# A change to a kernel

A Trainium2 kernel in raw Bass. Each change is traced through the code before it is run; then its result is given, and at the end why.

## The inputs

From the reference program:

~~~python
kernel_name = 'mk_vit_tower_cls_d2_tok_img1024_r4_1eea21'
~~~

The reference program's inputs, by name, type and shape:

~~~text
x: float32 [16, 3, 96, 96]
cls_tok: float32 [1, 1, 256]
L0_tok_ln1_w: float32 [768]
L0_tok_W: float32 [256, 768]
L0_tok_ln2_w: float32 [256]
L0_attn_qw: float16 [256, 256]
L0_attn_kw: float16 [256, 256]
L0_attn_vw: float16 [256, 256]
L0_attn_ow: float16 [256, 256]
L0_ffn_gate_w: float32 [16, 256]
L0_ffn_Wg: float32 [16, 1024, 256]
L0_ffn_Wu: float32 [16, 1024, 256]
L0_ffn_Wd: float32 [16, 256, 1024]
L0_ffn_Sg: float32 [512, 256]
L0_ffn_Su: float32 [512, 256]
L0_ffn_Sd: float32 [256, 512]
L1_attn_norm_in_g: float32 [256]
L1_attn_norm_in_b: float32 [256]
L1_attn_Wqkv: float32 [6, 768, 256]
L1_attn_bqkv: float32 [6, 768]
L1_attn_Wo: float32 [6, 256, 256]
L1_attn_bo: float32 [6, 256]
L1_attn_ln1_g: float32 [6, 256]
L1_attn_ln1_b: float32 [6, 256]
L1_attn_ln2_g: float32 [6, 256]
L1_attn_ln2_b: float32 [6, 256]
L1_attn_W1: float32 [6, 1024, 256]
L1_attn_b1: float32 [6, 1024]
L1_attn_W2: float32 [6, 256, 1024]
L1_attn_b2: float32 [6, 256]
L1_ffn_w_gate: float32 [704, 256]
L1_ffn_w_up: float32 [704, 256]
L1_ffn_w_down: float32 [256, 704]
~~~

## The kernel

This version passes the check below. Parts that the changes do not touch are left out, as marked.

~~~python
from contextlib import ExitStack
import numpy as np
import concourse.bass as bass
from concourse import mybir
from concourse.alu_op_type import AluOpType as ALU
F32 = mybir.dt.float32
F16 = mybir.dt.float16
BF16 = mybir.dt.bfloat16
I32 = mybir.dt.int32
F32R = mybir.dt.float32r
ACT = mybir.ActivationFunctionType
AX = mybir.AxisListType
P = 128
B, T, PT_TOK, D = 16, 37, 36, 256
NH, HD = 16, 16
C = D // P
# ... lines 17 to 27 left out
LAYERS, HID = 6, 1024
FM = HID // P
E, CAP = 16, 74
# ... lines 31 to 34 left out
NT = 5
NPAD = NT * P
FI = 704
FC = 6
LOW_COLS = 256
FTAIL = FI - (FC - 1) * P
# ... lines 41 to 70 left out
LN_FINAL = LN_LAYER0 + 2 * LAYERS
# ... lines 72 to 105 left out
PER_ROUND = {"r": 16, "w": 4, "q": 4, "k": 4, "v": 8, "s": 8, "t": 8, "o": 8, "p": 4, "f1": 16, "f2": 4}
# ... lines 107 to 109 left out
        self.bank = {j: (n + shift) % RING for n, j in enumerate(jobs)}
        self.before = {j: jobs[n - RING] if n >= RING else None for n, j in enumerate(jobs)}
def build(nc, a):
# ... lines 113 to 116 left out
    with ExitStack() as ctx:
        def sb(name, shape, dt=F32):
            return ctx.enter_context(nc.sbuf_tensor(name, shape, dt))
        def sem(name):
            return ctx.enter_context(nc.semaphore(name))
# ... lines 122 to 136 left out
        assert R_BASE + 4 * (2 * EM * D + EM * CAP) <= here()
        const = sb("const", [P, CONST_W])
        param = sb("param", [P, PARAM_W])
        lvec = sb("lvec", [P, LAYERS, LVEC_W])
        kbias = sb("kbias", [P, C * JH])
        vec = sb("vec", [P, 3 * C + FM])
        resid = sb("resid", [P, LAYERS, 2 * C])
# ... lines 144 to 171 left out
        def cut(at, n):
            assert at + n <= ARENA_N, (at, n)
            return arena[:, at:at + n], at + n
        at = 0
        v_, at = cut(at, 2 * C * HB * QROWS)
        Qe = v_.rearrange("p (h c b s q) -> p h c b s q", h=2, c=C, b=HB, s=JH)
        v_, at = cut(at, 2 * C * HB * KROWS)
        Ke = v_.rearrange("p (h c b g k) -> p h c b g k", h=2, c=C, b=HB, g=JH)
        TURNED_AT = at + HB * D
        v_, at = cut(at, B * D)
        Ve = v_.rearrange("p (b v) -> p b v", b=B)
        v_, at = cut(at, PSLOTS * SCOLS)
        Pr = v_.rearrange("p (s g k) -> p s g k", s=PSLOTS, k=KEYS)
        v_, at = cut(at, PSLOTS * C * QROWS)
        PTr = v_.rearrange("p (s c q) -> p s c q", s=PSLOTS, c=C)
        v_, at = cut(at, C * HB * KROWS)
        VT = v_.rearrange("p (c b g k) -> p c b g k", c=C, b=HB, g=JH)
        ATT_N = at
        v_, at = cut(at, FM * NHALF)
# ... lines 191 to 197 left out
        assert at + W1_N + W2_N + FM * NHALF <= ARENA_N
# ... lines 199 to 207 left out
        at = 0
# ... lines 209 to 211 left out
        v_, at = cut(at, PC * 2 * PATCH_COLS)
        patches = v_.rearrange("p (c h t) -> p c h t", c=PC, h=2)
        v_, at = cut(at, 2 * PC * NP_HALF)
        CNp = v_.rearrange("p (h c t) -> p h c t", h=2, c=PC)
        v_, at = cut(at, 2 * PC * NP_HALF)
        SQp = v_.rearrange("p (h c t) -> p h c t", h=2, c=PC)
        v_, at = cut(at, PC * D)
        Wt = v_.rearrange("p (c n) -> p c n", c=PC)
        QW_N = 2 * FC * D + 2 * FI
        assert ARENA_BASE == HF_BASE + 4 * FM * NHALF
# ... lines 222 to 226 left out
        at = QW_N - FM * NHALF
# ... lines 228 to 235 left out
        v_, at = cut(at, C * E * CAP)
# ... lines 237 to 240 left out
        v_, at = cut(at, OH_RING * OH_N)
# ... lines 242 to 244 left out
        v_, at = cut(at, NT * D)
# ... lines 246 to 251 left out
        v_, at = cut(at, EM * CAP)
        GE = v_
        v_, at = cut(at, EM * CAP)
# ... lines 255 to 259 left out
        v_, at = cut(at, 2 * D + N)
        v_, at = cut(at, N)
        SW = v_
        v_, at = cut(at, 1)
        wslot = v_
        v_, at = cut(at, NPAD)
        scoreT = v_
        v_, at = cut(at, NPAD)
        posn = v_
        v_, at = cut(at, 3 * NT * E)
        lg = v_.rearrange("p (i t e) -> p i t e", i=3, t=NT)
        v_, at = cut(at, 4 * NT + 8)
# ... lines 272 to 277 left out
        FW_N = 2 * C * FI + FC * D
        turned_, _ = cut(TURNED_AT, FW_N)
        def fp4_views(v_):
            return (v_[:, 0:2 * C * FI].rearrange("p (g c n) -> p g c n", g=2, c=C),
                    v_[:, 2 * C * FI:FW_N].rearrange("p (m n) -> p m n", m=FC))
        Wgu_turned, Wd_turned = fp4_views(turned_)
        fp4_store = nc.dram_tensor("fp4_weights", (P, FW_N), F32, kind="Internal").ap()
        at = 0
        v_, at = cut(at, FW_N)
        fp4_loaded = v_
        Wgu, Wd = fp4_views(v_)
        v_, at = cut(at, C * NPAD)
        XQ = v_.rearrange("p (c t) -> p c t", c=C)
        SG_N = 4
        v_, at = cut(at, SG_N * FHALF)
        SG = v_.rearrange("p (i n) -> p i n", i=SG_N)
        v_, at = cut(at, NT * FI)
        HT = v_.rearrange("p (i n) -> p i n", i=NT)
        v_, at = cut(at, FC * NPAD)
        HQ = v_.rearrange("p (m t) -> p m t", m=FC)
        QS = 48
        v_, at = cut(at, 4 * 2 * QS)
        qsmall = v_.rearrange("p (i k b) -> p i k b", i=4, k=2)
        assert at <= ATT_N
        XT = LW[:, 0:NT * D]
        qtmp = LW[:, NT * D:NT * D + FI]
        assert NT * D + FI <= WQKV_N + WO_N
        X_GROUPS = ((0, 2), (2, 3), (3, 5))
        x_chunks = [XT[:, lo * D:hi * D] for lo, hi in X_GROUPS]
        QCHUNK = [x_chunks[0], HT[:, 0, :], x_chunks[1], x_chunks[2]] + [HT[:, t, :] for t in range(1, NT - 1)]
# ... lines 308 to 313 stand in the diff
        bank = [ctx.enter_context(nc.psum_tensor(f"bank{i}", [P, 512], F32)) for i in range(8)]
        LNB = [bank[6], bank[7]]
        ld_patch2, patch_sum, patch_squared = sem("ld_patch2"), sem("patch_sum"), sem("patch_squared")
        ld_param, ld_gate, patch_stats_ready = sem("ld_param"), sem("ld_gate"), sem("patch_stats")
        mean_squared, eps_var_ready = sem("mean_squared"), sem("eps_var_ready")
        tok_w_scaled, patch_mean, o_last = sem("tok_w_scaled"), sem("patch_mean"), sem("o_last")
        mean_copied = sem("mean_copied")
        x0_scaled, xh0_ready, rope_read = sem("x0_scaled"), sem("xh0_ready"), sem("rope_read")
# ... lines 322 to 330 left out
        filled = {k: sem(f"{k}_psum") for k in PER_ROUND}
        ln_mean, ln_centred, ln_squared, ln_var = (sem(n) for n in ("ln_mean", "ln_centred", "ln_squared", "ln_var"))
# ... lines 333 to 344 left out
        sh_psum, sh_gelu, sh_mul = sem("sh_psum"), sem("sh_gelu"), sem("sh_mul")
        g_psum, u_psum, g_gelu, hh_ready = (sem(n) for n in ("g_psum", "u_psum", "g_gelu", "hh_ready"))
        wd_high, wd_low, hh_high, hh_low = (sem(n) for n in ("wd_high", "wd_low", "hh_high", "hh_low"))
        d_psum, eot_ready, sw_ready, scat_done = (sem(n) for n in ("d_psum", "eot_ready", "sw_ready", "scat_done"))
        sw_full, eot_split = sem("sw_full"), sem("eot_split")
        ut_lead, ut_split = sem("ut_lead"), sem("ut_split")
        h_added, xt_psum, xt_out, xq_psum, xq_out = (
            sem(n) for n in ("h_added", "xt_psum", "xt_out", "xq_psum", "xq_out"))
# ... lines 353 to 358 stand in the diff
        x_affine, xh_ready, hl_ready = sem("x_affine"), sem("xh_ready"), sem("hl_ready")
        hl_ready_pool = sem("hl_ready_pool")
        wh_ready = {n: sem(f"{n}_high") for n in ("qkv", "w1", "w2")}
        wl_ready = {n: sem(f"{n}_low") for n in ("qkv", "w1", "w2")}
        ln_sum, ln_sqsum = sem("ln_sum"), sem("ln_sqsum")
        released = {"r": rope_read, "w": w_ready, "q": q_ready, "k": k_ready, "v": v_ready, "s": s_shifted, "t": pt_ready, "o": o_ready,
                    "p": proj_added, "f1": gelu_ready, "f2": ffn_added}
        def nth(kind, i, r):
            return r * PER_ROUND[kind] + (i + 1)
        def nth_enc(kind, i, r):
            return (r - 1) * PER_ROUND[kind] + (i + 1)
        def ln_count(seq, h):
            if isinstance(seq, tuple):
                last = isinstance(seq[0], int) and seq[0] == LAYERS - 1 and seq[1] == 1 and h == 1
# ... lines 373 to 376 left out
        def mean_count(seq, h):
            if seq is LN_ATT0:
                return h + 1
            if isinstance(seq, tuple):
                last = isinstance(seq[0], int) and seq[0] == LAYERS - 1 and seq[1] == 1 and h == 1
# ... lines 382 to 426 left out
        def three(wname, k, cols, xh, xl):
            _, wh, wl, _ = SPLIT[wname]
            return [(wh[:, k, cols], xh), (wl[:, k, cols], xh), (wh[:, k, cols], xl)]
        def stream_pairs(wname, cols, h):
            parts = [three(wname, kc, cols, XH[:, h, kc, :], XL[:, h, kc, :]) for kc in range(C)]
# ... lines 432 to 444 left out
        def skipped(l, h, which):
            return 1 if isinstance(l, int) and l == LAYERS - 1 and (h, which) == (1, 0) else 0
# ... lines 447 to 450 left out
        TURN_GROUPS = [(g, m) for g in range(2) for m in range(0, FC, 2)] + [(2, m) for m in range(0, FC, 2)]
# ... lines 452 to 457 left out
        def _(sp):
# ... lines 459 to 467 left out
            sp.wait_ge(filled["p"], nth("p", 3, 0))
# ... lines 469 to 485 left out
            for k, name in enumerate(("fg", "fu")):
                view = QW[:, k * FC * D:(k + 1) * FC * D].rearrange("p (m n) -> p m n", m=FC)
                sp.dma_start(view[:, 0:FC - 1, :], a[name][0:(FC - 1) * P, :].rearrange("(m p) n -> p m n", p=P)
                             ).then_inc(ld_fp4, 16)
                sp.dma_start(view[0:FTAIL, FC - 1, :], a[name][(FC - 1) * P:FI, :]).then_inc(ld_fp4, 16)
            sp.dma_start(QW[:, 2 * FC * D:QW_N].rearrange("p (m n) -> p m n", m=2),
# ... lines 492 to 512 left out
            def move_turned(to, back, s):
                tail = 2 * C * FI + (FC - 1) * D
                sp.dma_start(to[:, 0:tail], back[:, 0:tail]).then_inc(s, 16)
                sp.dma_start(to[0:FTAIL, tail:FW_N], back[0:FTAIL, tail:FW_N]).then_inc(s, 16)
            sp.wait_ge(w_turned_out, len(TURN_GROUPS))
            move_turned(fp4_store, turned_, fp4_stored)
            with sp.Fori(1, LAYERS) as l:
                sp.wait_ge(filled["v"], nth("v", 7, l))
                load_layer(l)
                sp.wait_ge(filled["p"], nth("p", 3, l))
                load_rest(l, "wo", LW_AT["wo"], WO_N, ld_wo)
                sp.wait_ge(filled["f1"], nth_enc("f1", 15, l))
                load_rest(l, "w1", LW_AT["w1"], W1_N, ld_w1)
                sp.wait_ge(filled["f2"], nth_enc("f2", 3, l))
                load_rest(l, "w2", LW_AT["w2"], W2_N, ld_w2)
            sp.wait_ge(fp4_stored, 32)
            sp.wait_ge(filled["s"], nth("s", 7, LAYERS))
# ... lines 530 to 536 left out
        def _(pe):
            ident = cst("ident")
            mm = nc.tensor.matmul
            def ln_mean_of(seq, h, ones):
                nch, nt, _, _ = ln_geometry(seq)
                if isinstance(seq, tuple):
                    last = mm(LNB[h][:, 0:nt], ones[:, :], RSUM[:, :], start=True, stop=True)
                else:
                    src = ln_source(seq, h)
                    for c in range(nch):
                        last = mm(ln_bank(seq, h)[:, 0:nt], ones[:, :], src[:, c, :], start=(c == 0), stop=(c == nch - 1))
                last.then_inc(ln_mean, 1)
            def ln_var_of(seq, h, ones):
# ... lines 550 to 555 left out
                for t, (t0, _) in enumerate(var_tiles(nt)):
                    for c in range(nch):
                        last = mm(ln_bank(seq, h)[:, VAR_AT + t:VAR_AT + t + 1], sq[:, h, c, t0:t0 + P], ones[:, 0:1],
# ... lines 559 to 567 left out
            def free_bank(r, plan, key, needs=None):
                prev = plan.before[key]
                if prev is not None:
                    if needs is not None and needs[0] == prev[0]:
                        needs = (needs[0], max(needs[1], prev[1]))
                    elif prev[0] not in ("f1", "f2") and key[0] not in ("f1", "f2"):
                        pe.wait_ge(released[prev[0]], nth(prev[0], prev[1], r))
# ... lines 575 to 578 left out
            def count_in(plan, job, r, key):
# ... lines 580 to 584 left out
                return (nth_enc if job[0] == "f1" else nth)(job[0], job[1], r)
            def products(o, pairs):
                for i, (w, x) in enumerate(pairs):
                    last = mm(o, w, x, start=(i == 0), stop=(i == len(pairs) - 1))
                return last
            def two_products(r, plan, keys, pairs, high_count, low_count):
                for part in range(2):
                    for key, all_pairs in zip(keys, pairs):
                        o = bank_of(plan, key)[:, 0:NHALF]
                        if part == 0:
                            free_bank(r, plan, key)
                        for i in (range(2 * C) if part == 0 else range(2 * C, 3 * C)):
                            if key is keys[0] and part == 0 and i % 2 == 0:
# ... lines 598 to 600 left out
                            last = mm(o, *all_pairs[i], start=(i == 0), stop=(i == 3 * C - 1))
                        if part == 1:
                            last.then_inc(filled[key[0]], 1)
# ... lines 604 to 606 left out
            def turn_v(r, plan, h, which=range(4)):
                for i in which:
# ... lines 609 to 615 left out
                    last.then_inc(filled["v"], 1)
            def scores(r, plan, p):
# ... lines 618 to 620 left out
                if 2 * p % HB == 0:
                    pe.wait_ge(q_ready, nth("q", 2 * h + 1, r))
                    pe.wait_ge(k_ready, nth("k", 2 * h + 1, r))
                o = bank_of(plan, key)
                m0 = P + (0 if plan.first else KROWS)
                mm(o[0:QROWS, 0:2 * SCOLS], amask[:, 0:QROWS],
                   amask[:, m0:m0 + KROWS].unsqueeze(1).to_broadcast([P, 2 * C, KROWS]), start=True, stop=False,
                   skip_group_check=True)
                for i in range(2):
                    bb = (2 * p + i) % HB
                    for c in range(C):
                        col = i * SCOLS + c * KROWS
                        last = mm(o[0:QROWS, col:col + KROWS], Qe[:, h, c, bb].rearrange("p s q -> p (s q)"),
                                  Ke[:, at_half(plan, h), c, bb].rearrange("p g k -> p (g k)"), start=False, stop=True,
                                  skip_group_check=True)
                last.then_inc(filled["s"], 1)
            def transpose_probs(r, plan, p):
                key = ("t", p)
                free_bank(r, plan, key)
                pe.wait_ge(p_ready, nth("t", p, r))
# ... lines 641 to 648 left out
                last.then_inc(filled["t"], 1)
            def values(r, plan, g4, chunks=range(C)):
                h = g4 // 2
                for c in chunks:
                    key = ("o", 2 * g4 + c)
                    free_bank(r, plan, key, ("t", 2 * g4 + 1))
                    if c == 0:
                        pe.wait_ge(v_ready, nth("v", 4 * h + 3, r))
                    o = bank_of(plan, key)
                    for i in range(4):
                        b = 4 * g4 + i
                        last = mm(o[:, i * QROWS:(i + 1) * QROWS],
                                  Ve[0:KROWS, at_half(plan, h) * HB + b % HB, c * P:(c + 1) * P],
                                  PTr[0:KROWS, b % PSLOTS, c, :], start=True, stop=True)
                    last.then_inc(filled["o"], 1)
            def project_out(r, plan, h, w_out):
                for kc in range(C):
                    for c in range(C):
# ... lines 667 to 669 left out
                        elif c == 0:
                            if plan.first and h == 1:
                                pe.wait_ge(o_last, 1)
                            else:
                                pe.wait_ge(o_ready, nth("o", 4 * h + 3, r))
                        o = bank_of(plan, key)
                        last = mm(o[:, 0:NHALF], w_out[:, kc, c * P:(c + 1) * P], OB[:, h, kc, :],
                                  start=(kc == 0), stop=(kc == C - 1))
                        if kc == C - 1:
                            last.then_inc(filled["p"], 1)
            pe.wait_ge(setup_done, 1)
            def tokens(h, c, lo, hi):
                o = bank[2 * h + c]
                for kc in range(lo, hi):
# ... lines 684 to 687 left out
                    last = mm(o[:, 0:PATCH_COLS], Wt[:, kc, c * P:(c + 1) * P], patches[:, kc, h, :],
# ... lines 689 to 691 left out
            def patch_stats(h):
                pe.wait_ge(patch_sum, 2 * h + 2)
                for k, at in ((0, MU_AT), (1, EX_AT)):
                    for t, (t0, _) in enumerate(var_tiles(NP_HALF)):
                        last = mm(bank[5][:, at + t:at + t + 1], R[:, h, k, t0:t0 + P], ones_p[:, 0:1],
                                  start=True, stop=True)
                last.then_inc(patch_stats_ready, 1)
            def patch_mean_of(h):
                pe.wait_ge(patch_sum, 2 * h + 1)
                mm(LNB[h][:, 0:NP_HALF], ones_p[:, :], R[:, h, 0, 0:NP_HALF], start=True, stop=True
# ... lines 702 to 721 left out
            def block0_products(key, g, c, h, first):
                free_bank(0, BLOCK0, key)
                o = bank_of(BLOCK0, key)[:, 0:NHALF]
                for part in (XH, XL):
                    for kc in range(C):
                        if first and part is XH:
# ... lines 728 to 730 left out
                        last = mm(o, W0R[:, kc, g, c * P:(c + 1) * P], part[:, h, kc, :],
                                  start=(part is XH and kc == 0), stop=(part is XL and kc == C - 1))
                last.then_inc(filled[key[0]], 1)
# ... lines 734 to 784 left out
            def mark(ins, name=None):
                done[0] += 1
                ins.then_inc(moe_pe, 1)
                if name:
                    assert MOE_PE[name] == done[0], (name, done[0])
            def gate_logits(t):
                for kc in range(C):
                    last = mm(bank[0][:, t * E:(t + 1) * E], U[:, kc, t * P:(t + 1) * P], gate_w[:, kc, :],
# ... lines 793 to 823 left out
            for i in range(2 * SM_):
# ... lines 825 to 830 left out
                for g in range(2):
                    for kc in range(C):
                        last = mm(bank[2 * g + i % 2][:, 0:NHALF], Ws_gu[:, g, kc, m * P:(m + 1) * P],
# ... lines 834 to 838 left out
            def shared_down(kc):
                for c, t0, n, bk, col, opens in ACC:
                    last = mm(bank[bk][:, col:col + n], Ws_d[:, kc, c * P:(c + 1) * P], HS[:, kc, t0:t0 + n],
# ... lines 842 to 852 left out
            for q in range(4):
                pe.wait_ge(moe_dve, MOE_DVE[f"onehot{q}"])
                for c in range(C):
# ... lines 856 to 858 left out
                    for t in range(NT):
                        for part in (UT_H, UT_L):
                            last = mm(bank[i % 4][:, 0:4 * CAP], part[:, t, c * P:(c + 1) * P],
                                      OH[:, q % OH_RING, t, :, :].rearrange("p e s -> p (e s)"),
                                      start=(t == 0 and part is UT_H), stop=(t == NT - 1 and part is UT_L))
                    mark(last, f"xg{i}")
            pe.wait_ge(moe_act, MOE_ACT["xg7"])
            def expert_up(e, s, u):
# ... lines 867 to 870 left out
                for half in range(2):
                    o = bank[2 * u + half]
                    for m in range(4):
                        for kc in range(C):
                            mi = 4 * half + m
                            last = mm(o[:, m * CAP:(m + 1) * CAP], w[:, kc, mi * P:(mi + 1) * P],
# ... lines 877 to 891 left out
            def expert_down(e, s):
# ... lines 893 to 896 left out
                for m in range(EM):
# ... lines 898 to 900 left out
                    for i, (hid_part, w_part) in enumerate(parts):
                        last = mm(bank[4][0:CAP, 0:D], hid_part, w_part,
                                  start=(m == 0 and i == 0), stop=(m == EM - 1 and i == 2))
                last.then_inc(d_psum, 1)
            def expert_scatter(e):
                pe.wait_ge(eot_split, idx(e) + 1)
                pe.wait_ge(sw_ready, idx(e) + 1)
                for c, t0, n, bk, col, opens in ACC:
                    for part in (EOT_H, EOT_L):
                        last = mm(bank[bk][:, col:col + n], part[0:CAP, c * P:(c + 1) * P], SHOT[0:CAP, t0:t0 + n],
# ... lines 911 to 928 left out
            def turn_weights(lo, hi):
                for k in range(lo, hi):
# ... lines 931 to 934 left out
                    for j in range(2):
                        m = m0 + j
                        rows = P if m < FC - 1 else FTAIL
                        for c in range(C):
                            if g < 2:
                                at = (g * FC + m) * D + c * P
                                last = nc.tensor.transpose(o[:, c * 2 * P + j * P:c * 2 * P + j * P + rows],
                                                           QW[0:rows, at:at + P], ident[0:rows, 0:rows])
                            else:
                                at = 2 * FC * D + c * FI + m * P
                                last = nc.tensor.transpose(o[0:rows, j * D + c * P:j * D + (c + 1) * P],
                                                           QW[:, at:at + rows], ident)
# ... lines 947 to 964 left out
                pe.wait_ge(ln_normed, normed_count(LN_FINAL, 0 if i == 0 else 1))
                if i == 1:
                    pe.wait_ge(xq_out, 1)
                for t in range(lo, hi):
                    for kc in range(C):
                        at = (t - lo) * D + kc * P
                        last = nc.tensor.transpose(o[:, at:at + P], U[:, kc, t * P:(t + 1) * P], ident)
                last.then_inc(xt_psum, 1)
# ... lines 973 to 979 stand in the diff
                        last = nc.tensor.transpose(o[:, at:at + P], XT[:, t * D + kc * P:t * D + (kc + 1) * P], ident)
                last.then_inc(xq_psum, 1)
            def gate_up(t, nh, gs=(0, 1)):
                k = 2 * t + nh
                for g in gs:
                    o = bank[GU_BANKS[GU_PAIR[k]][g]]
                    if g == 0:
                        pe.wait_ge(ld_turned, 32)
                        pe.wait_ge(xq_out, 1 if t < 2 else 2 if t == 2 else 3)
                        before = [j for j in range(k) if GU_PAIR[j] == GU_PAIR[k]]
                        if before:
                            pe.wait_ge(h_mul, before[-1] + 1)
                    for kc in range(C):
                        last = mm(o[:, 0:FHALF], XQ[:, kc, t * P:(t + 1) * P], Wgu[:, g, kc, nh * FHALF:(nh + 1) * FHALF],
# ... lines 994 to 996 left out
            def phase(x, y):
                plan = PHASE[x and x[0], y and y[0]]
                if y:
# ... lines 1000 to 1003 left out
                    def up(*ms):
                        for m in ms:
                            key = ("f1", FM * hy + m)
                            free_bank(ry, plan, key)
                            products(bank_of(plan, key)[:, 0:NHALF], up_pairs(m)).then_inc(filled["f1"], 1)
# ... lines 1009 to 1012 left out
                    def down():
# ... lines 1014 to 1019 left out
                        for m, c in order:
# ... lines 1021 to 1025 left out
                            for i, (w, moving) in enumerate(parts):
                                last = mm(bank_of(plan, keys[c])[:, 0:NHALF], w, moving,
                                          start=(m == 0 and i == 0), stop=(m == FM - 1 and i == 2))
                            if m == FM - 1:
                                last.then_inc(filled["f2"], 1)
                if x:
# ... lines 1032 to 1038 left out
                    def qkv_pairs(g, c):
                        cols = slice(g * D + c * P, g * D + (c + 1) * P)
                        return stream_pairs("qkv", cols, hx)
                    project_v(rx, plan, hx, lambda c: qkv_pairs(2, c), high_count, low_count)
                    def queries_or_keys(c, *kinds):
                        for kind in kinds:
# ... lines 1045 to 1047 left out
                            products(bank_of(plan, key)[:, 0:NHALF], qkv_pairs(g, c)
                                     ).then_inc(filled[kind], 1)
                if x:
                    if y:
                        pe.wait_ge(proj_added, nth("p", 2 * hy, ry))
# ... lines 1053 to 1117 left out
            with pe.Fori(0, LAYERS - 1) as l:
                phase((1, l), (0, l))
                phase((0, l + 1), (1, l))
            phase((1, LAYERS - 1), (0, LAYERS - 1))
            phase(None, (1, LAYERS - 1))
# ... lines 1123 to 1131 left out
            turn_x(1)
            turn_x(2)
            turn_xq(1)
            gate_up(2, 0)
            gate_up(2, 1)
            turn_xq(2)
            gate_up(3, 0)
            gate_up(3, 1)
# ... lines 1140 to 1146 stand in the diff
                        pe.wait_ge(xq_out, 3)
                    for i in range(3):
                        m = 3 * part + i
# ... lines 1150 to 1190 stand in the diff
            f = nc.scalar.activation
            def ln_square(seq, h):
                nch, nt, cn, sq = ln_geometry(seq)
                act.wait_ge(ln_centred, mean_count(seq, h))
                f(sq[:, h, :, 0:nt], cn[:, h, :, 0:nt], ACT.Square).then_inc(ln_squared, 1)
            def ln_root(seq, h):
                act.wait_ge(ln_var, ln_count(seq, h))
                f(ln_sd[:, h, :], LNB[h][:, VAR_AT:VAR_AT + 3], ACT.Sqrt, bias=eps1[:, :]).then_inc(ln_std, 1)
            def exponent(r, p):
                act.wait_ge(s_shifted, nth("s", p, r))
# ... lines 1201 to 1203 left out
            def values_out(r, plan, h):
                for c in range(C):
                    act.wait_ge(filled["w"], nth("w", 2 * h + c, r))
# ... lines 1207 to 1209 left out
            def probs_out(r, plan, p):
                act.wait_ge(filled["t"], nth("t", p, r))
                if plan.first and 2 * p >= PSLOTS:
                    act.wait_ge(filled["o"], nth("o", 2 * (p // 2 - 2) + 1, r))
# ... lines 1214 to 1259 left out
            def gather_values(g4, chunks=range(C)):
                h = g4 // 2
                for c in chunks:
                    n = nth("o", 2 * g4 + c, 0)
                    act.wait_ge(filled["o"], n)
# ... lines 1265 to 1303 left out
            act.wait_ge(filled["v"], nth("v", 3, 0))
# ... lines 1305 to 1330 left out
            def mark(ins, name):
                done[0] += 1
                ins.then_inc(moe_act, 1)
                assert MOE_ACT[name] == done[0], (name, done[0])
# ... lines 1335 to 1374 left out
            def high_hidden(e2, e1):
                for half in range(2):
# ... lines 1377 to 1379 left out
                    cols = slice(half * 4 * CAP, (half + 1) * 4 * CAP)
                    f(HH_H[:, cols], HH[:, cols], ACT.Copy).then_inc(hh_high, 1)
# ... lines 1382 to 1408 left out
            def turned_out(lo, hi):
                for k in range(lo, hi):
# ... lines 1411 to 1417 left out
                    elif m0 + 2 < FC:
                        last = f(Wd_turned[:, m0:m0 + 2, :].rearrange("p m n -> p (m n)"), o[:, 0:2 * D], ACT.Copy)
                    else:
                        f(Wd_turned[:, m0, :], o[:, 0:D], ACT.Copy)
                        last = f(Wd_turned[0:FTAIL, m0 + 1, :], o[0:FTAIL, D:2 * D], ACT.Copy)
# ... lines 1423 to 1432 left out
            def x_turned_out(i):
                lo, hi = X_GROUPS[i]
                act.wait_ge(xt_psum, i + 1)
                f(XT[:, lo * D:hi * D], bank[6 if i < 2 else 7][:, 0:(hi - lo) * D], ACT.Copy).then_inc(xt_out, 1)
# ... lines 1437 to 1452 left out
            def phase(x, y):
# ... lines 1454 to 1465 left out
                if x:
                    act.wait_ge(kbias_ready, lx + 1)
                    def keys(c):
                        act.wait_ge(filled["k"], nth_enc("k", 2 * hx + c, rx))
# ... lines 1470 to 1479 left out
                if y:
# ... lines 1481 to 1484 left out
                    for m in range(FM):
                        act.wait_ge(filled["f1"], nth_enc("f1", FM * hy + m, ly + 1))
# ... lines 1487 to 1515 left out
            with act.Fori(0, LAYERS - 1) as l:
# ... lines 1517 to 1520 left out
            phase((1, LAYERS - 1), (0, LAYERS - 1))
            phase(None, (1, LAYERS - 1))
            def silu(t, nh):
                k = 2 * t + nh
                act.wait_ge(gu_psum, k + 1)
                if k >= SG_N:
                    act.wait_ge(h_mul, k - SG_N + 1)
                f(SG[:, k % SG_N, :], bank[GU_BANKS[GU_PAIR[k]][0]][:, 0:FHALF], ACT.Silu).then_inc(silu_out, 1)
            def h_quantised_out(t):
                for part in range(2):
                    act.wait_ge(hq_psum, 2 * t + part + 1)
                    whole = 3 if part == 0 else 2
                    last = f(HQ[:, 3 * part:3 * part + whole, t * P:(t + 1) * P],
                             bank[6 + part][:, 0:whole * P].rearrange("p (m n) -> p m n", m=whole), ACT.Copy)
                    if part == 1:
                        last = f(HQ[0:FTAIL, FC - 1, t * P:(t + 1) * P], bank[7][0:FTAIL, 2 * P:3 * P], ACT.Copy)
                    last.then_inc(hq_out, 1)
# ... lines 1538 to 1557 left out
        def _(pool):
# ... lines 1559 to 1569 left out
            def split_part(name, lo, hi):
                value, high, low = (t.rearrange("p c n -> p (c n)") for t in SPLIT[name][:3])
                for at in range(lo, hi, LOW_COLS):
                    cols = slice(at, at + LOW_COLS)
                    last = nc.gpsimd.tensor_tensor(low[:, cols], value[:, cols], high[:, cols], ALU.subtract)
# ... lines 1575 to 1587 left out
                nc.gpsimd.tensor_tensor(SQ[:, h, 0, :], SQ[:, h, 0, :], SQ[:, h, 1, :], ALU.add).then_inc(ln_sqsum, 1)
            def times_blocks(n, k, out):
                x = QCHUNK[n]
                nb = x.shape[1] // FP4_BLOCK
                x = x.rearrange("p (b i) -> p b i", i=FP4_BLOCK)
                nc.gpsimd.tensor_tensor(x, x, qsmall[:, n % 4, k, 0:nb].unsqueeze(2).to_broadcast([P, nb, FP4_BLOCK]),
                                        ALU.mult).then_inc(out, 1)
            def divide(n):
# ... lines 1596 to 1602 stand in the diff
                    pool.wait_ge(wh_ready["w1"], y[1] + 1)
                    pool.wait_ge(x_ready, y[1] * 4 + 4)
                    split_part("w1", 0, FM * P)
                if y:
                    add_squares(y[1], 0, y[0])
                    if y[0] == 0:
                        split_part("w1", FM * P, 2 * FM * P).then_inc(wl_ready["w1"], 1)
                        split_weights("w2", y[1])
                    if not x:
                        divide(0)
# ... lines 1613 to 1618 left out
                else:
                    multiply(0)
                if y:
                    add_squares(y[1], 1, y[0])
                if late_split(x) and late_split(x)[0] == "qkv":
                    split_weights(*late_split(x))
            phase((0, 0), None)
            with pool.Fori(0, LAYERS - 1) as l:
# ... lines 1627 to 1637 stand in the diff
            divide(7)
            divide(8)
            for n in range(6, 9):
                multiply(n)
        @block.vector
        def _(dve):
            v = nc.vector
            steps = [0]
# ... lines 1646 to 1662 left out
            def spread_values(r, plan, h, which=(0, 1, 2, 3)):
                for i in which:
                    key = ("v", 4 * h + i)
                    dve.wait_ge(filled["v"], nth("v", 4 * h + i, r))
# ... lines 1667 to 1680 left out
            def row_max(r, plan, p):
                dve.wait_ge(filled["s"], nth("s", p, r))
                v.tensor_reduce(pair_view(smax, p), score_view(plan, p), AX.X, ALU.max).then_inc(s_max, 1)
            def shift(r, plan, p):
                dve.wait_ge(s_max, nth("s", p, r))
# ... lines 1686 to 1688 left out
            def row_sum(r, p):
                dve.wait_ge(p_exp, nth("s", p, r))
                v.tensor_reduce(pair_view(ssum, p), pair_probs(p), AX.X, ALU.add).then_inc(s_sum, 1)
            def row_recip(r, p):
                dve.wait_ge(s_sum, nth("s", p, r))
                v.reciprocal(pair_view(srec, p), pair_view(ssum, p)).then_inc(s_rec, 1)
            def gather_values(r, plan, g4, bias, chunks=range(C)):
                h = g4 // 2
                for c in chunks:
                    n = nth("o", 2 * g4 + c, r)
                    dve.wait_ge(filled["o"], n)
# ... lines 1700 to 1790 left out
            def rope(h, c, which=(0, 1)):
                n = 2 * h + c
                for k in which:
                    ct, st = (("cos_q", "sin_q"), ("cos_k", "sin_k"))[k]
                    j = 2 * (2 * n + k)
                    for i, table in enumerate((ct, st)):
                        dve.wait_ge(filled["r"], j + i + 1)
# ... lines 1798 to 1805 left out
            def last_values():
                h, c = 1, C - 1
                dve.wait_ge(filled["o"], nth("o", 7, 0))
# ... lines 1809 to 1816 left out
            def add_projected(h):
                for c in range(C):
                    i = 2 * h + c
                    dve.wait_ge(filled["p"], i + 1)
# ... lines 1821 to 1908 left out
            def mark(ins, name=None):
                done[0] += 1
                ins.then_inc(moe_dve, 1)
                if name:
                    assert MOE_DVE[name] == done[0], (name, done[0])
# ... lines 1914 to 1960 left out
            for k in range(2):
                at = ((k + 1) * FC - 1) * D
                last = v.memset(QW[FTAIL:P, at:at + D], 0.0)
# ... lines 1964 to 1989 left out
            def low_hidden(e2):
                for half in range(2):
                    dve.wait_ge(hh_high, e2 + (half + 1))
                    cols = slice(half * 4 * CAP, (half + 1) * 4 * CAP)
                    v.tensor_tensor(HH_L[:, cols], HH[:, cols], HH_H[:, cols], ALU.subtract).then_inc(hh_low, 1)
            def expert_hidden(e2):
                for half in range(2):
                    dve.wait_ge(g_gelu, e2 + (half + 1))
                    dve.wait_ge(u_psum, e2 + (half + 1))
                    cols = slice(half * 4 * CAP, (half + 1) * 4 * CAP)
                    v.tensor_tensor(HH[:, cols], GE[:, cols], bank[2 + half][:, 0:4 * CAP], ALU.mult
# ... lines 2001 to 2076 left out
            def set_residual_bias():
                def cols(name, lo, hi):
                    o, n = LVEC[name]
                    return lvec[:, lo:hi, o:o + n]
                v.tensor_copy(resid[:, 0:1, 0:C], cols("bo", 0, 1))
                v.tensor_tensor(resid[:, 1:LAYERS, 0:C], cols("bo", 1, LAYERS), cols("ln2_b", 0, LAYERS - 1), ALU.add)
                link(v.tensor_tensor(resid[:, :, C:2 * C], cols("b2", 0, LAYERS), cols("ln1_b", 0, LAYERS), ALU.add))
            dve.wait_ge(ld_lvec, 16)
            set_kbias(0)
            set_vec(0)
            set_residual_bias()
            def quant_scale(n):
# ... lines 2089 to 2095 stand in the diff
                link(v.tensor_scalar(scale, scale, 1.0 / 6.0, 1e-12, ALU.mult, ALU.max))
                link(v.reciprocal(inv, scale))
                v.tensor_scalar(inv, inv, 1.0 - 2.0 ** -23, None, ALU.mult).then_inc(q_scaled, 1)
            def quant_round(n):
                x = QCHUNK[n]
# ... lines 2101 to 2107 stand in the diff
                v.tensor_tensor(x, x, t0, ALU.subtract).then_inc(q_rounded, 1)
            def add_stream(h):
                dve.wait_ge(x_affine, chunk_count(xa_count(LAYERS - 1, h, 1), C - 1))
                for c in range(C):
                    hv = H[:, c, h * NHALF:(h + 1) * NHALF]
                    last = v.scalar_tensor_tensor(hv, XD[:, h, c, :], lv(LAYERS - 1, "ln2_b", c), hv, ALU.add, ALU.add)
                last.then_inc(h_added, 1)
                dve.wait_ge(h_added, h + 1)
            def phase(x, y):
# ... lines 2117 to 2136 left out
                if x:
# ... lines 2138 to 2140 left out
                    for c in range(C):
                        dve.wait_ge(filled["q"], nth_enc("q", 2 * hx + c, rx))
# ... lines 2143 to 2180 left out
                else:
                    low_hidden(*range(1, FM // 2))
                    dve.wait_ge(xt_out, 1)
                    quant_scale(0)
                    quant_round(0)
                if y:
                    for c in range(C):
                        dve.wait_ge(filled["f2"], nth_enc("f2", 2 * hy + c, ry))
# ... lines 2189 to 2191 left out
                    add_chunks(hy, ffn_added, nth("f2", 2 * hy + 1, ry))
# ... lines 2193 to 2208 left out
                if x:
                    for c in range(C):
                        dve.wait_ge(filled["p"], nth("p", 2 * hx + c, rx))
# ... lines 2212 to 2214 left out
                    add_chunks(hx, proj_added, nth("p", 2 * hx + 1, rx))
            phase((0, 0), None)
            with dve.Fori(0, LAYERS - 1) as l:
# ... lines 2218 to 2221 left out
            phase((1, LAYERS - 1), (0, LAYERS - 1))
            phase(None, (1, LAYERS - 1))
            def multiply_gate(t, nh):
                k = 2 * t + nh
                dve.wait_ge(silu_out, k + 1)
                v.tensor_tensor(HT[:, t, nh * FHALF:(nh + 1) * FHALF], SG[:, k % SG_N, :],
                                bank[GU_BANKS[GU_PAIR[k]][1]][:, 0:FHALF], ALU.mult).then_inc(h_mul, 1)
            def scale_hidden(t):
                dve.wait_ge(h_mul, 2 * t + 2)
                for n in sorted(set(Q_HID[t])):
                    quant_scale(n)
            def add_out(t):
                cols = tile_cols(t)
                dve.wait_ge(down_psum, t + 1)
                o = bank[DOWN_BANK[t]][:, 0:C * P].rearrange("p (c n) -> p c n", c=C)[:, :, 0:cols.stop - cols.start]
                v.tensor_tensor(U[:, :, cols], o, H[:, :, cols], ALU.add).then_inc(out_added, 1)
            add_stream(1)
            multiply_gate(0, 0)
            multiply_gate(0, 1)
            ln_centre(LN_FINAL, 1)
# ... lines 2242 to 2257 stand in the diff
                scale_hidden(t + 1)
                quant_round(Q_HID[t][0])
            for n in Q_HID[NT - 1]:
                quant_round(n)
            for t in range(NT - 1):
                add_out(t)
            cols = tile_cols(NT - 1)
            for c in range(C):
                dve.wait_ge(down_psum, NT + c)
                last = v.tensor_tensor(U[:, c, cols], bank[2 + c][:, 0:cols.stop - cols.start], H[:, c, cols], ALU.add)
# ... lines 2268 to 2315 left out
def _layout(i):
    def split(w, chunks):
        return w.reshape(chunks, P, -1).transpose(1, 0, 2)
# ... lines 2319 to 2330 left out
    lw = np.concatenate([w.transpose(0, 2, 1).reshape(LAYERS, w.shape[2] // P, P, w.shape[1]).transpose(0, 2, 1, 3)
                         .reshape(LAYERS, P, -1) for w in enc.values()], axis=2)
    lvec = np.concatenate([i[f"L1_attn_{n}"].reshape(LAYERS, -1, P).transpose(0, 2, 1)
# ... lines 2334 to 2359 left out
~~~

## The check

Each version is built for the chip and then run in the instruction-level simulator with its race detector on. The run must end, and the outputs must be finite and agree with the reference within bounds. A version can fail by a data race, a semaphore race, a deadlock, NaN or inf, wrong values, a read of memory that it has not written, or a refusal by the build. The simulator fills memory that was never written with NaN and refuses most reads of bytes that still belong to an earlier tile.

## Change 1, to the kernel above

~~~diff
--- before.py
+++ after.py
@@ -308,6 +308,10 @@
         QCHUNK += [HT[:, NT - 1, 0:3 * P], HT[:, NT - 1, 3 * P:FI]]
         Q_X = (0, 2, 3)
         Q_HID = ((1, 1), (4, 4), (5, 5), (6, 6), (7, 8))
+        ROUND_ORDER = (0, 2, 3, 1, 4, 5, 6, 7, 8)
+        assert len(ROUND_ORDER) == len(QCHUNK)
+        def rounded_count(n):
+            return ROUND_ORDER.index(n) + 1
         GU_PAIR = tuple(k % 3 for k in range(2 * NT))
         GU_BANKS = ((0, 1), (4, 5), (2, 3))
         DOWN_BANK = (4, 5, 0, 1)
@@ -353,6 +357,7 @@
         gu_psum, silu_out, h_mul, hq_psum, hq_out = (
             sem(n) for n in ("gu_psum", "silu_out", "h_mul", "hq_psum", "hq_out"))
         down_psum, out_added = sem("down_psum"), sem("out_added")
+        tail_zeroed = sem("tail_zeroed")
         q_scaled, q_divided, q_rounded, q_done = (sem(n) for n in ("q_scaled", "q_divided", "q_rounded", "q_done"))
         dve_step = sem("dve_step")
         w_ready = sem("w_ready")
@@ -973,7 +978,7 @@
             def turn_xq(i):
                 lo, hi = X_GROUPS[i]
                 o = bank[6 if i < 2 else 7]
-                pe.wait_ge(q_done, Q_X[i] + 1)
+                pe.wait_ge(q_done, rounded_count(Q_X[i]))
                 for t in range(lo, hi):
                     for kc in range(C):
                         at = (t - lo) * D + kc * P
@@ -1140,7 +1145,7 @@
             def turn_h(t):
                 for part in range(2):
                     o = bank[6 + part]
-                    pe.wait_ge(q_done, Q_HID[t][part] + 1)
+                    pe.wait_ge(q_done, rounded_count(Q_HID[t][part]))
                     if t > 0:
                         pe.wait_ge(hq_out, 2 * (t - 1) + part + 1)
                     else:
@@ -1150,41 +1155,45 @@
                         rows = P if m < FC - 1 else FTAIL
                         last = nc.tensor.transpose(o[0:rows, i * P:(i + 1) * P], HT[:, t, m * P:m * P + rows], ident)
                     last.then_inc(hq_psum, 1)
-            def down_tile(t):
-                pe.wait_ge(hq_out, 2 * t + 2)
-                pe.wait_ge(h_mul, 8 if t < 2 else 2 * NT)
+            def down_tile(t, chunks=range(C)):
+                if 0 in chunks:
+                    pe.wait_ge(hq_out, 2 * t + 2)
+                    pe.wait_ge(h_mul, 8 if t < 2 else 2 * NT)
                 cols = tile_cols(t)
                 n = cols.stop - cols.start
-                for c in range(C):
+                for c in chunks:
                     for m in range(FC):
-                        rows = P if m < FC - 1 else FTAIL
-                        last = mm(bank[DOWN_BANK[t]][:, c * P:c * P + n], Wd[0:rows, m, c * P:(c + 1) * P],
-                                  HQ[0:rows, m, cols], start=(m == 0), stop=(m == FC - 1))
-                last.then_inc(down_psum, 1)
+                        last = mm(bank[DOWN_BANK[t]][:, c * P:c * P + n], Wd[:, m, c * P:(c + 1) * P],
+                                  HQ[:, m, cols], start=(m == 0), stop=(m == FC - 1))
+                if C - 1 in chunks:
+                    last.then_inc(down_psum, 1)
             def down_last():
                 t = NT - 1
                 cols = tile_cols(t)
                 n = cols.stop - cols.start
-                for m in range(FC):
-                    if m % 3 == 0:
-                        pe.wait_ge(hq_out, 2 * t + m // 3 + 1)
-                    rows = P if m < FC - 1 else FTAIL
+                for part in range(2):
+                    pe.wait_ge(hq_out, 2 * t + part + 1)
                     for c in range(C):
-                        last = mm(bank[2 + c][:, 0:n], Wd[0:rows, m, c * P:(c + 1) * P], HQ[0:rows, m, cols],
-                                  start=(m == 0), stop=(m == FC - 1))
-                        if m == FC - 1:
+                        for m in range(3 * part, 3 * part + 3):
+                            last = mm(bank[2 + c][:, 0:n], Wd[:, m, c * P:(c + 1) * P], HQ[:, m, cols],
+                                      start=(m == 0), stop=(m == FC - 1))
+                        if part == 1:
                             last.then_inc(down_psum, 1)
             turn_h(0)
             gate_up(4, 0)
             gate_up(4, 1)
             turn_h(1)
+            pe.wait_ge(tail_zeroed, 2)
             down_tile(0)
-            down_tile(1)
-            for t in range(2, NT - 1):
-                turn_h(t)
-                down_tile(t)
-            pe.wait_ge(h_mul, 2 * NT)
+            down_tile(1, (0,))
+            turn_h(2)
+            down_tile(1, (1,))
+            down_tile(2, (0,))
+            turn_h(3)
+            down_tile(2, (1,))
+            down_tile(3, (0,))
             turn_h(NT - 1)
+            down_tile(3, (1,))
             down_last()
         @block.scalar
         def _(act):
@@ -1596,7 +1605,7 @@
                 pool.wait_ge(q_scaled, n + 1)
                 times_blocks(n, 1, q_divided)
             def multiply(n):
-                pool.wait_ge(q_rounded, n + 1)
+                pool.wait_ge(q_rounded, rounded_count(n))
                 times_blocks(n, 0, q_done)
             def phase(x, y):
                 if y and y[0] == 0:
@@ -1627,11 +1636,18 @@
                 phase((1, l), (0, l))
                 phase((0, l + 1), (1, l))
             phase((1, LAYERS - 1), (0, LAYERS - 1))
+            pool.wait_ge(filled["o"], nth("o", 7, LAYERS))
+            nc.gpsimd.memset(HQ[FTAIL:P, FC - 1, :], 0.0).then_inc(tail_zeroed, 1)
+            nc.gpsimd.memset(Wd[FTAIL:P, FC - 1, :], 0.0).then_inc(tail_zeroed, 1)
+            pool.wait_ge(tail_zeroed, 2)
             phase(None, (1, LAYERS - 1))
-            for n in range(1, 4):
-                divide(n)
-                multiply(n)
+            divide(1)
+            divide(2)
+            divide(3)
+            multiply(2)
+            multiply(3)
             divide(4)
+            multiply(1)
             for n in range(4, 6):
                 divide(n + 1)
                 multiply(n)
@@ -2089,7 +2105,7 @@
                 x = QCHUNK[n]
                 nb = x.shape[1] // FP4_BLOCK
                 if n >= 4:
-                    dve.wait_ge(q_done, n - 3)
+                    dve.wait_ge(q_done, rounded_count(n - 4))
                 scale, inv = qsmall[:, n % 4, 0, 0:nb], qsmall[:, n % 4, 1, 0:nb]
                 link(v.tensor_reduce(scale, x.rearrange("p (b k) -> p b k", k=FP4_BLOCK), AX.X, ALU.max,
                                      apply_absolute_value=True))
@@ -2101,7 +2117,7 @@
                 t0 = qtmp[:, 0:x.shape[1]]
                 dve.wait_ge(q_divided, n + 1)
                 if n:
-                    dve.wait_ge(q_rounded, n)
+                    dve.wait_ge(q_rounded, rounded_count(n) - 1)
                 link(v.tensor_scalar(t0.bitcast(I32), x.bitcast(I32), 0x7F800000, None, ALU.bitwise_and))
                 link(v.tensor_scalar(t0, t0, 1.0, 1.5 * 2.0 ** 22, ALU.max, ALU.mult))
                 link(v.tensor_tensor(x, x, t0, ALU.add))
@@ -2242,16 +2258,15 @@
             scale_hidden(0)
             ln_recip(LN_FINAL, 1)
             ln_scale(LN_FINAL, 1, U[:, :, NHALF:N])
+            for i in range(1, 3):
+                dve.wait_ge(xt_out, i + 1)
+                quant_scale(Q_X[i])
+            quant_round(Q_X[1])
+            multiply_gate(1, 0)
+            quant_round(Q_X[2])
+            multiply_gate(1, 1)
+            scale_hidden(1)
             quant_round(Q_HID[0][0])
-            dve.wait_ge(xt_out, 2)
-            quant_scale(Q_X[1])
-            multiply_gate(1, 0)
-            quant_round(Q_X[1])
-            dve.wait_ge(xt_out, 3)
-            quant_scale(Q_X[2])
-            multiply_gate(1, 1)
-            quant_round(Q_X[2])
-            scale_hidden(1)
             for t in range(1, NT - 1):
                 multiply_gate(t + 1, 0)
                 multiply_gate(t + 1, 1)
~~~

### Trace

1. Hunks in order.
 - Hunk 1 adds `ROUND_ORDER` and `rounded_count`.
 - Hunk 2 adds semaphore `tail_zeroed`.
 - Hunks 3 and 4 re-index the `q_done` waits of `turn_xq` and `turn_h`.
 - Hunk 5 makes the down products contract over 128 rows of `Wd` and `HQ`, splits `down_tile` by chunk, reorders `down_last`, interleaves the `turn_h` calls, and drops one `h_mul` wait.
 - Hunk 6 re-indexes `q_rounded` in `multiply`.
 - Hunk 7 adds a Pool wait, two memsets and a new divide/multiply order.
 - Hunks 8 and 9 re-index the DVE waits.
 - Hunk 10 reorders scaling and rounding on DVE.

2. Do the real orders equal `(0, 2, 3, 1, 4, 5, 6, 7, 8)`?
 - DVE rounds 0 in the last phase, then `quant_round(Q_X[1])`=2, `Q_X[2]`=3, `Q_HID[0][0]`=1. The loop gives 4, 5, 6 for t=1, 2, 3, and the tail gives 7, 8. This matches.
 - Pool multiplies 0 in the phase, then 2, 3, 1, then 4, 5, then 6, 7, 8. This matches, so `q_done` and `q_rounded` share one index.
 - Scales stay in natural order: 0, 1 (`scale_hidden(0)`), 2, 3, 4, 5, 6, 7, 8. Divides are 0 to 8 too, so `q_scaled, n + 1` and `q_divided, n + 1` stay right.

3. Can a `qsmall` slot (`n % 4`) be overwritten early?
 - Scale 4 waits `q_done` ≥ 1 (multiply 0). Scale 5 waits 4 (multiply 1). Scale 6 waits 2 (multiply 2).
 - Scale 7 waits 3 (multiply 3), and scale 8 waits 5 (multiply 4).
 - Each is the slot's previous user. `qtmp` is serialised by `rounded_count(n) - 1`: round 2 waits 1, round 3 waits 2, round 1 waits 3, round 4 waits 4.

4. Do DVE and Pool wait on each other in a ring?
 - Pool's divides 1, 2, 3 need `q_scaled` 2, 3, 4, all issued by DVE before round 2. Multiplies 2 and 3 need rounds 2 and 3.
 - `divide(4)` needs scale 4, which DVE issues before round 1. Multiply 1 follows and needs `q_rounded` 4.
 - Scale 5 needs multiply 1, whose needs were all issued earlier. Divide 5 then runs, multiply 4 needs round 4 (issued after scale 5), and divide 6 needs scale 6 (issued before round 5).
 - Scale 8 needs `q_done` 5, which is multiply 4, placed before divide 6. Rounds 6, 7, 8 need divides 6, 7, 8, issued after scales 7 and 8. No ring closes here.

5. Does the earlier `xt_out` 3 wait block DVE?
 - It now precedes round 2. PE issues `turn_x(1)`, `turn_x(2)`, then `turn_xq(1)`, so `turn_x(2)` does not need round 2. It needs `ln_normed` of half 1, from the `ln_scale` just before, and `xq_out` is asked only at i == 1, for 1.
 - `gate_up` k=3 needs `h_mul` 1 and k=2 needs none, so earlier PE work does not need `multiply_gate(1, 0)`.
 - Would ACT drain `xq_psum` 2 before `x_turned_out(2)`? ACT's call order (lines 1538 to 1557) is left out. PE's printed order agrees with the safe one, and nothing printed makes a ring. `silu` k=2, 3 waits no `h_mul`, as `SG_N` is 4.

6. PE waits for gates.
 - k=4 needs `h_mul` 2, k=5 needs 3, k=6 needs 4, all met by `multiply_gate(1, 1)`. k=7 needs 5, from `multiply_gate(2, 0)` after round 1.
 - `turn_h(0)` needs `q_done` 4, and DVE needs no later PE gate for that. k=8 needs 6 and k=9 needs 7; `multiply_gate(3, 1)` uses k=7, already issued.
 - `turn_h(1)` needs `q_done` 5, so round 4, after scale 5. It closes.

7. The interleaved downs.
 - `down_tile(0)` writes bank 4 after `h_mul` 8, past the last use of pair (4, 5) at k=7. `down_tile(1, (0,))` writes bank 5 after `hq_out` 4.
 - `turn_h(2)` writes banks 6 and 7 after `hq_out` 3 and 4. `down_tile(1, (1,))` skips its waits, but the same queue already took them for chunk 0.
 - Each chunk group opens at m=0 and stops at m=5 before the next in that bank. The Trainium skill's PSUM page says `first_mm` clears bits and not data, so chunk 0's finished sums survive chunk 1's start.
 - `down_psum` rises only with chunk 1, giving 1 to 4 in tile order; `add_out(t)` reads after t + 1.
 - Tiles 2 and 3 use banks 0 and 1 after `h_mul` 10. `turn_h(3)` asks `hq_out` 5 and 6, and `turn_h(4)` asks 7 and 8. Their `q_done` values are 7, then 8 and 9.
 - The removed `h_mul` 10 wait is covered by `down_tile(2, (0,))`, earlier on the same queue. This also guards banks 2 and 3 in `down_last`.

8. `down_last`: part 0 does m=0..2 on bank 2 then bank 3 after `hq_out` 9; part 1 does m=3..5 after 10. The two open groups sit in different banks. Increments come as 5 for c=0 and 6 for c=1, matching `NT + c`.

9. Who writes the new rows 64..127 (`FTAIL` = 704 - 640 = 64) of m=5?
 - The DMA writes `to[0:FTAIL, tail:FW_N]` and ACT writes `HQ[0:FTAIL, FC - 1, ...]`; neither touches the upper half. The memsets fill both, `HQ` over all `NPAD` columns.
 - PE waits `tail_zeroed` 2 before the first down. Only the two memsets increment it, so 2 means both. Zeros times zeros add nothing. Both operands are SBUF, legal for Pool, starting at partition 64.
 - The column range `[:, 0:tail]` of the other DMA ends where `Wd`'s m=5 begins, at 4096, so it does not meet the memset.

10. Do the memsets hit live attention data? `HQ` and `Wd` share the arena with `Qe` to `VT` (`at <= ATT_N`).
 - Pool first waits `filled["o"]` ≥ nth("o", 7, LAYERS) = 6·8 + 8 = 56, the last value product of round 6. The skill's TensorE page says matmuls complete in program order, so earlier scores and transposes are done.
 - `Pr` is read by `row_sum` before `p_ready`, which the transposes wait on; `PTr` feeds the value products themselves. `Ke` was last read by scores. Every printed access is ordered through that count.

11. Can Pool's wait for 56 deadlock?
 - It follows Pool's `phase((1, 5), (0, 5))`, in which PE runs half 1's attention of the last layer. Work held back is `phase(None, (1, 5))`, whose `add_squares` serves y=(1, 5), after attention. Pool's `normalise` for that half and its `add_squares` for y=(0, 5) sit in the phase with x, ahead of the wait, so the value products are not behind held work. It closes.

12. Forecast: the riskiest new access is the `HQ`/`Wd` tail memset over aliased attention memory, closed by `pool.wait_ge(filled["o"], nth("o", 7, LAYERS))`. The remaining doubt is ACT's unprinted order around `x_turned_out(2)`, which could only give a hang. No printed line shows a fault, so a pass is expected.

Verdict before the run: it passes the check (chance of passing: 83 in 100).

### Result

The version passed the check. It also gave the right result on a Trainium2 chip.

## Why change 1 passed

A near version failed with a data race:

~~~text
RaceCondition: Serialization hazard (Pool instruction with Q7 core 0 writing SBUF partitions 64-79 then Pool instruction with Q7 core 4 writing SBUF partitions 64-79): the earlier instruction is Pool instruction #276 and engine Pool is only synchronized with Pool instructions through #274 when the current instruction issues; two Q7 cores both reading, or both writing, the same 16 SBUF partitions at the same time can corrupt data and hang the Pool engine (seen on trn2 hardware). Make the Pool engine wait for the earlier instruction's completion before it issues the current one.
Earlier instruction:
[cut]
~~~

From that version to this one:

~~~diff
--- before.py
+++ after.py
@@ -1184,5 +1184,5 @@
             gate_up(4, 1)
             turn_h(1)
-            pe.wait_ge(tail_zeroed, 1)
+            pe.wait_ge(tail_zeroed, 2)
             down_tile(0)
             down_tile(1, (0,))
@@ -1638,6 +1638,7 @@
             phase((1, LAYERS - 1), (0, LAYERS - 1))
             pool.wait_ge(filled["o"], nth("o", 7, LAYERS))
-            nc.gpsimd.memset(HQ[FTAIL:P, FC - 1, :], 0.0)
+            nc.gpsimd.memset(HQ[FTAIL:P, FC - 1, :], 0.0).then_inc(tail_zeroed, 1)
             nc.gpsimd.memset(Wd[FTAIL:P, FC - 1, :], 0.0).then_inc(tail_zeroed, 1)
+            pool.wait_ge(tail_zeroed, 2)
             phase(None, (1, LAYERS - 1))
             divide(1)
~~~

The change could most easily have broken on the Pool engine itself. Both added memsets use `[FTAIL:P, ...]`, with `FTAIL` = 704 - 5·128 = 64, so they start at partition 64 and Q7 core 0 writes partitions 64-79. A Pool instruction over all 128 partitions starts at 0, so there core 4 writes 64-79. Queue order does not hold core 4 back until core 0 has finished. The Trainium skill's GPSIMD page says that consecutive Pool instructions are no barrier between cores. The message adds that two cores writing the same 16 partitions can corrupt data and hang the engine.

Here each memset increments `tail_zeroed`, and `pool.wait_ge(tail_zeroed, 2)` stands before `phase(None, (1, LAYERS - 1))`, so later full-width Pool work issues only after both have completed. The near version lacked that Pool wait and counted only the `Wd` memset. Its message shows core 0 and then core 4 on 64-79, with Pool synchronised only through #274 while the earlier write is #276. That write is likely one of the memsets, and the later one likely the first full-width Pool write of that phase. The two memsets share a start partition, so between themselves their core maps agree. The PE wait of 2 then covers both zeroed areas.

The trace in hindsight. No step's reasoning is false here, but step 1 lists one Pool wait in hunk 7, where the diff adds two. The recount agrees throughout: rounding order, `q_done` values 4, 5, 7, 8 and 9, the `h_mul` waits, tail offset 4096, and `filled["o"]` at 56. Step 9 gave the reason the zeros reach PE, and step 10 the ordering against aliased attention data. Neither tested the memsets' partition-64 start against neighbouring Pool instructions, nor mentioned `pool.wait_ge(tail_zeroed, 2)`; the near version broke there. Step 5 rested on ACT's left-out order around `x_turned_out(2)`, and steps 10 and 11 partly on left-out phase code. The pass settles the doubt about a hang for this build.

To carry over. When a Pool instruction starting at a partition other than 0 is added beside full-width Pool instructions, work out which Q7 core serves each 16 partitions in both, and look for a Pool wait on the earlier one's completion, since a wait on PE does not order Pool's own cores.
